# Software-pipeline reordering in the layer loop of a raw-semaphore Flamingo block: V staging depth, PE turn order, ScalarE and VectorE slot order

A Trainium2 kernel in raw Bass, reviewed for correctness before it was run.

## The reference

~~~python
import numpy as np
import jax
import jax.numpy as jnp
def _softmax(x, axis=-1):
    return jax.nn.softmax(x, axis=axis)
def _gelu(x):
    return jax.nn.gelu(x, approximate=True)
def _silu(x):
    return jax.nn.silu(x)
def _sigmoid(x):
    return jax.nn.sigmoid(x)
def _layernorm(x, axis=-1, eps=1e-05):
    m = jnp.mean(x, axis=axis, keepdims=True)
    v = jnp.var(x, axis=axis, keepdims=True)
    return (x - m) / jnp.sqrt(v + eps)
def _scatter_add(tgt, idx, src, axis=0):
    return tgt.at[idx].add(src)
def _segment_sum(src, seg, n):
    return jax.ops.segment_sum(src, seg, n)
kernel_name = 'mk_flamingo_gated_d1_seqx_r8_c8f56e'
def setup_inputs(seed: int=0):
    np.random.seed(seed)
    _w = jnp.asarray
    def _rec_inputs():
        import jax
        import jax.numpy as jnp
        _rk = jax.random.key(seed)
        x = 7.22e-05 + 1 * jax.random.normal(jax.random.fold_in(_rk, 1), (4, 512, 128), jnp.float32)
        _lenS = 512 - jax.random.randint(jax.random.fold_in(_rk, 7), (4,), 0, max(1, 512 // 4) + 1, jnp.int32)
        _lenS2 = 77 - jax.random.randint(jax.random.fold_in(_rk, 8), (4,), 0, max(1, 77 // 4) + 1, jnp.int32)
        _ctx_1024P = jax.random.normal(jax.random.fold_in(_rk, 11), (4, 16, 128), jnp.float32)
        _ctx_1024c = jax.random.dirichlet(jax.random.fold_in(_rk, 511), 0.3 * jnp.ones((16,), jnp.float32), (4, 77))
        _ctx_1024t = jnp.einsum('bsk,bkd->bsd', _ctx_1024c, _ctx_1024P)
        _ctx_1024t = _ctx_1024t * jax.lax.rsqrt(jnp.mean(jnp.square(_ctx_1024t)) + 1e-12) * 0.953939
        ctx_1024 = 4.13588e-05 + 0.999923 * (_ctx_1024t + 0.3 * jax.random.normal(jax.random.fold_in(_rk, 611), (4, 77, 128), jnp.float32))
        _g = jax.random.normal(jax.random.fold_in(_rk, 9001), (2, 1), jnp.float32)
        _g = jnp.sign(_g) * jnp.maximum(jnp.abs(_g), 1.0) + (_g == 0) * 1.0
        g_xattn = _g[0]
        g_ffn = _g[1]
        return (x, ctx_1024, g_xattn, g_ffn)
    x, ctx_1024, g_xattn, g_ffn = _rec_inputs()
    def _L0_xattn_setup():
        import jax, jax.numpy as jnp
        import numpy as np
        C = 128
        B, SQ, SKV = (4, 256, 256)
        key = jax.random.key(seed)
        ks = jax.random.split(key, 10)
        s = 1.0 / np.sqrt(C)
        return {'x': jax.random.normal(ks[0], (B, SQ, C), jnp.float32), 'content_embeddings': jax.random.normal(ks[1], (B, SKV, C), jnp.float32), 'Wq': jax.random.normal(ks[2], (C, C), jnp.float32) * s, 'bq': jnp.zeros((C,), jnp.float32), 'Wk': jax.random.normal(ks[3], (C, C), jnp.float32) * s, 'bk': jnp.zeros((C,), jnp.float32), 'Wv': jax.random.normal(ks[4], (C, C), jnp.float32) * s, 'bv': jnp.zeros((C,), jnp.float32), 'Wo': jax.random.normal(ks[5], (C, C), jnp.float32) * s, 'bo': jnp.zeros((C,), jnp.float32)}
    _L0_xattn_all = _L0_xattn_setup()
    _L0_xattn_in = {k: v for k, v in _L0_xattn_all.items() if k in ('Wq', 'bq', 'Wk', 'bk', 'Wv', 'bv', 'Wo', 'bo')}
    del _L0_xattn_all
    def _L0_ffn_setup():
        import jax, jax.numpy as jnp
        import numpy as np
        DIM = 128
        DEPTH = 6
        HEADS = 16
        DIM_HEAD = 64
        WINDOW = 32
        INNER = HEADS * DIM_HEAD
        DIM_INNER = int(DIM * 4 * 2 / 3)
        QK_SCALE = 8.0
        def shift_tokens(t):
            a, s = jnp.split(t, 2, -1)
            s = jnp.pad(s, ((0, 0), (1, 0), (0, 0)))[:, :-1]
            return jnp.concatenate([a, s], -1)
        def l2norm(t):
            return t / jnp.maximum(jnp.linalg.norm(t, axis=-1, keepdims=True), 1e-12)
        def rotate_half(x):
            x1, x2 = jnp.split(x, 2, -1)
            return jnp.concatenate([-x2, x1], -1)
        def rotary_tables(n):
            half = jnp.arange(0, DIM_HEAD, 2, dtype=jnp.float32)
            inv_freq = 1.0 / 10000.0 ** (half / DIM_HEAD)
            t = jnp.arange(n, dtype=jnp.float32)
            freqs = t[:, None] * inv_freq[None, :]
            freqs = jnp.concatenate([freqs, freqs], -1)
            base_scale = (half + 0.4 * DIM_HEAD) / (1.4 * DIM_HEAD)
            power = (t - n // 2) / (WINDOW // 2)
            scale = base_scale[None, :] ** power[:, None]
            scale = jnp.concatenate([scale, scale], -1)
            return (freqs, scale)
        def local_attention(q, k, v):
            b, h, n, d = q.shape
            w = WINDOW
            nw = n // w
            bq = q.reshape(b, h, nw, w, d)
            bk = k.reshape(b, h, nw, w, d)
            bv = v.reshape(b, h, nw, w, d)
            def look(t):
                p = jnp.pad(t, ((0, 0), (0, 0), (1, 0), (0, 0), (0, 0)))
                return jnp.concatenate([p[:, :, :nw], p[:, :, 1:]], axis=3)
            bk2, bv2 = (look(bk), look(bv))
            seq = jnp.arange(n).reshape(nw, w)
            seq_p = jnp.pad(seq, ((1, 0), (0, 0)), constant_values=-1)
            jt = jnp.concatenate([seq_p[:nw], seq_p[1:]], axis=1)
            it = seq[:, :, None]
            jb = jt[:, None, :]
            mask = (it < jb) | (it > jb + w) | (jb == -1)
            sim = jnp.einsum('bhwie,bhwje->bhwij', bq, bk2) * QK_SCALE
            sim = jnp.where(mask, -jnp.finfo(sim.dtype).max, sim)
            attn = jax.nn.softmax(sim, -1)
            out = jnp.einsum('bhwij,bhwje->bhwie', attn, bv2)
            return out.reshape(b, h, n, d)
        def attn_layer(x, Wqkv, qs, ksc, Wo):
            b, n, _ = x.shape
            qkv = x @ Wqkv
            q, k, v = jnp.split(qkv, 3, -1)
            sh = lambda t: t.reshape(b, n, HEADS, DIM_HEAD).transpose(0, 2, 1, 3)
            q, k, v = (sh(q), sh(k), sh(v))
            q = l2norm(q) * qs
            k = l2norm(k) * ksc
            freqs, scale = rotary_tables(n)
            cos, sin = (jnp.cos(freqs), jnp.sin(freqs))
            q = q * cos * scale + rotate_half(q) * sin * scale
            inv = 1.0 / scale
            k = k * cos * inv + rotate_half(k) * sin * inv
            out = local_attention(q, k, v)
            out = out.transpose(0, 2, 1, 3).reshape(b, n, INNER)
            return out @ Wo
        def ffn_layer(x, g, bln, W1, b1, W2, b2):
            mu = x.mean(-1, keepdims=True)
            var = ((x - mu) ** 2).mean(-1, keepdims=True)
            xn = (x - mu) / jnp.sqrt(var + 1e-05) * g + bln
            hg = xn @ W1 + b1
            a, gate = jnp.split(hg, 2, -1)
            return a * jax.nn.gelu(gate, approximate=False) @ W2 + b2
        key = jax.random.key(seed)
        ks = jax.random.split(key, 8)
        B, N = (2, 256)
        init = lambda k, shape: jax.random.normal(k, shape, jnp.float32) * 0.02
        return {'x': jax.random.normal(ks[0], (B, N, DIM), jnp.float32), 'Wqkv': init(ks[1], (DEPTH, DIM, 3 * INNER)), 'q_scale': jnp.ones((DEPTH, DIM_HEAD), jnp.float32), 'k_scale': jnp.ones((DEPTH, DIM_HEAD), jnp.float32), 'Wo': init(ks[2], (DEPTH, INNER, DIM)), 'ln_g': jnp.ones((DEPTH, DIM), jnp.float32), 'ln_b': jnp.zeros((DEPTH, DIM), jnp.float32), 'W1': init(ks[3], (DEPTH, DIM, 2 * DIM_INNER)), 'b1': jnp.zeros((DEPTH, 2 * DIM_INNER), jnp.float32), 'W2': init(ks[4], (DEPTH, DIM_INNER, DIM)), 'b2': jnp.zeros((DEPTH, DIM), jnp.float32)}
    _L0_ffn_all = _L0_ffn_setup()
    _L0_ffn_in = {k: v for k, v in _L0_ffn_all.items() if k in ('Wqkv', 'q_scale', 'k_scale', 'Wo', 'ln_g', 'ln_b', 'W1', 'b1', 'W2', 'b2')}
    del _L0_ffn_all
    return {'x': x, 'ctx_1024': ctx_1024, 'g_xattn': g_xattn, 'g_ffn': g_ffn, 'L0_xattn_Wq': _L0_xattn_in['Wq'], 'L0_xattn_bq': _L0_xattn_in['bq'], 'L0_xattn_Wk': _L0_xattn_in['Wk'], 'L0_xattn_bk': _L0_xattn_in['bk'], 'L0_xattn_Wv': _L0_xattn_in['Wv'], 'L0_xattn_bv': _L0_xattn_in['bv'], 'L0_xattn_Wo': _L0_xattn_in['Wo'], 'L0_xattn_bo': _L0_xattn_in['bo'], 'L0_ffn_Wqkv': _L0_ffn_in['Wqkv'], 'L0_ffn_q_scale': _L0_ffn_in['q_scale'], 'L0_ffn_k_scale': _L0_ffn_in['k_scale'], 'L0_ffn_Wo': _L0_ffn_in['Wo'], 'L0_ffn_ln_g': _L0_ffn_in['ln_g'], 'L0_ffn_ln_b': _L0_ffn_in['ln_b'], 'L0_ffn_W1': _L0_ffn_in['W1'], 'L0_ffn_b1': _L0_ffn_in['b1'], 'L0_ffn_W2': _L0_ffn_in['W2'], 'L0_ffn_b2': _L0_ffn_in['b2']}
def reference(x, ctx_1024, g_xattn, g_ffn, L0_xattn_Wq, L0_xattn_bq, L0_xattn_Wk, L0_xattn_bk, L0_xattn_Wv, L0_xattn_bv, L0_xattn_Wo, L0_xattn_bo, L0_ffn_Wqkv, L0_ffn_q_scale, L0_ffn_k_scale, L0_ffn_Wo, L0_ffn_ln_g, L0_ffn_ln_b, L0_ffn_W1, L0_ffn_b1, L0_ffn_W2, L0_ffn_b2):
    import jax
    import jax.numpy as jnp
    def _L0_xattn_ref(x, content_embeddings, Wq, bq, Wk, bk, Wv, bv, Wo, bo):
        import jax, jax.numpy as jnp
        import numpy as np
        C = 128
        B, SQ, SKV = (4, 256, 256)
        queries = x @ Wq.T + bq
        keys = content_embeddings @ Wk.T + bk
        values = content_embeddings @ Wv.T + bv
        scale = 1.0 / jnp.sqrt(jnp.asarray(C, x.dtype))
        scores = jnp.einsum('bqc,bkc->bqk', queries, keys) * scale
        attn = jax.nn.softmax(scores, axis=-1)
        attended = jnp.einsum('bqk,bkc->bqc', attn, values)
        out = x + attended
        return out @ Wo.T + bo
    def _L0_ffn_ref(x, Wqkv, q_scale, k_scale, Wo, ln_g, ln_b, W1, b1, W2, b2):
        import jax, jax.numpy as jnp
        import numpy as np
        DIM = 128
        DEPTH = 6
        HEADS = 16
        DIM_HEAD = 64
        WINDOW = 32
        INNER = HEADS * DIM_HEAD
        DIM_INNER = int(DIM * 4 * 2 / 3)
        QK_SCALE = 8.0
        def shift_tokens(t):
            a, s = jnp.split(t, 2, -1)
            s = jnp.pad(s, ((0, 0), (1, 0), (0, 0)))[:, :-1]
            return jnp.concatenate([a, s], -1)
        def l2norm(t):
            return t / jnp.maximum(jnp.linalg.norm(t, axis=-1, keepdims=True), 1e-12)
        def rotate_half(x):
            x1, x2 = jnp.split(x, 2, -1)
            return jnp.concatenate([-x2, x1], -1)
        def rotary_tables(n):
            half = jnp.arange(0, DIM_HEAD, 2, dtype=jnp.float32)
            inv_freq = 1.0 / 10000.0 ** (half / DIM_HEAD)
            t = jnp.arange(n, dtype=jnp.float32)
            freqs = t[:, None] * inv_freq[None, :]
            freqs = jnp.concatenate([freqs, freqs], -1)
            base_scale = (half + 0.4 * DIM_HEAD) / (1.4 * DIM_HEAD)
            power = (t - n // 2) / (WINDOW // 2)
            scale = base_scale[None, :] ** power[:, None]
            scale = jnp.concatenate([scale, scale], -1)
            return (freqs, scale)
        def local_attention(q, k, v):
            b, h, n, d = q.shape
            w = WINDOW
            nw = n // w
            bq = q.reshape(b, h, nw, w, d)
            bk = k.reshape(b, h, nw, w, d)
            bv = v.reshape(b, h, nw, w, d)
            def look(t):
                p = jnp.pad(t, ((0, 0), (0, 0), (1, 0), (0, 0), (0, 0)))
                return jnp.concatenate([p[:, :, :nw], p[:, :, 1:]], axis=3)
            bk2, bv2 = (look(bk), look(bv))
            seq = jnp.arange(n).reshape(nw, w)
            seq_p = jnp.pad(seq, ((1, 0), (0, 0)), constant_values=-1)
            jt = jnp.concatenate([seq_p[:nw], seq_p[1:]], axis=1)
            it = seq[:, :, None]
            jb = jt[:, None, :]
            mask = (it < jb) | (it > jb + w) | (jb == -1)
            sim = jnp.einsum('bhwie,bhwje->bhwij', bq, bk2) * QK_SCALE
            sim = jnp.where(mask, -jnp.finfo(sim.dtype).max, sim)
            attn = jax.nn.softmax(sim, -1)
            out = jnp.einsum('bhwij,bhwje->bhwie', attn, bv2)
            return out.reshape(b, h, n, d)
        def attn_layer(x, Wqkv, qs, ksc, Wo):
            b, n, _ = x.shape
            qkv = x @ Wqkv
            q, k, v = jnp.split(qkv, 3, -1)
            sh = lambda t: t.reshape(b, n, HEADS, DIM_HEAD).transpose(0, 2, 1, 3)
            q, k, v = (sh(q), sh(k), sh(v))
            q = l2norm(q) * qs
            k = l2norm(k) * ksc
            freqs, scale = rotary_tables(n)
            cos, sin = (jnp.cos(freqs), jnp.sin(freqs))
            q = q * cos * scale + rotate_half(q) * sin * scale
            inv = 1.0 / scale
            k = k * cos * inv + rotate_half(k) * sin * inv
            out = local_attention(q, k, v)
            out = out.transpose(0, 2, 1, 3).reshape(b, n, INNER)
            return out @ Wo
        def ffn_layer(x, g, bln, W1, b1, W2, b2):
            mu = x.mean(-1, keepdims=True)
            var = ((x - mu) ** 2).mean(-1, keepdims=True)
            xn = (x - mu) / jnp.sqrt(var + 1e-05) * g + bln
            hg = xn @ W1 + b1
            a, gate = jnp.split(hg, 2, -1)
            return a * jax.nn.gelu(gate, approximate=False) @ W2 + b2
        for i in range(DEPTH):
            x = attn_layer(shift_tokens(x), Wqkv[i], q_scale[i], k_scale[i], Wo[i]) + x
            x = ffn_layer(shift_tokens(x), ln_g[i], ln_b[i], W1[i], b1[i], W2[i], b2[i]) + x
        return x
    x = x + jnp.tanh(g_xattn[0]) * _L0_xattn_ref(_layernorm(x, axis=-1), ctx_1024, L0_xattn_Wq, L0_xattn_bq, L0_xattn_Wk, L0_xattn_bk, L0_xattn_Wv, L0_xattn_bv, L0_xattn_Wo, L0_xattn_bo)
    x = x + jnp.tanh(g_ffn[0]) * _L0_ffn_ref(_layernorm(x, axis=-1), L0_ffn_Wqkv, L0_ffn_q_scale, L0_ffn_k_scale, L0_ffn_Wo, L0_ffn_ln_g, L0_ffn_ln_b, L0_ffn_W1, L0_ffn_b1, L0_ffn_W2, L0_ffn_b2)
    return x
_drawn_inputs = setup_inputs
def setup_inputs(seed=0):
    import zlib
    import numpy as np
    out = dict(_drawn_inputs(seed))
    spreads = {'L0_xattn_bq': (0.0, 0.421),
     'L0_xattn_bk': (0.0, 0.8),
     'L0_xattn_bv': (0.0, 0.1),
     'L0_xattn_bo': (0.0, 0.1),
     'L0_ffn_q_scale': (1.0, 0.6),
     'L0_ffn_k_scale': (1.0, 0.6),
     'L0_ffn_ln_g': (1.0, 0.6),
     'L0_ffn_ln_b': (0.0, 0.8),
     'L0_ffn_b1': (0.0, 0.1),
     'L0_ffn_b2': (0.0, 0.1)}
    factors = {}
    for name, (base, spread) in spreads.items():
        noise = np.random.default_rng([zlib.crc32(name.encode()), seed]).standard_normal(out[name].shape)
        drawn = base * np.exp(spread * noise) if base else spread * noise
        out[name] = jnp.asarray(drawn.astype(out[name].dtype))
    for name, factor in factors.items():
        out[name] = (out[name] * factor).astype(out[name].dtype)
    return out
~~~

## The kernel before

This version passed the check below.

Parts that the change does not touch are left out, as marked.

~~~python
from contextlib import ExitStack
import numpy as np
import concourse.bass as bass
from concourse import mybir
F32 = mybir.dt.float32
BF16 = mybir.dt.bfloat16
ALU = mybir.AluOpType
ACT = mybir.ActivationFunctionType
AX = mybir.AxisListType
P = 128
B, N, C = 4, 512, 128
CTX = 77
DEPTH, HEADS, DH, WIN = 6, 16, 64, 32
INNER = HEADS * DH
DFF = 341
TPG = N // P
GROUPS = DEPTH * B
HALVES = 2
UPG = TPG * HALVES
UNITS = GROUPS * UPG
HU = HEADS // HALVES
HP = HU // 2
UW = HU * DH
NW = P // WIN
BLK = [(0, 128), (128, 128), (256, DFF - 256)]
KO = INNER // P
LN_EPS = 1e-5
NORM_MIN = 1e-12
LN_SHIFT = 2.0 ** 16
SLOTS = UNITS + 22
RINGS = 3
HALF = N // 2
VS = 6
def constants():
    f = np.float32
    half = np.arange(0, DH, 2, dtype=f)
    inv_freq = (f(1.0) / f(10000.0) ** (half / f(DH))).astype(f)
    t = np.arange(N, dtype=f)
    freqs = t[:, None] * inv_freq[None, :]
    base = (half + f(0.4 * DH)) / f(1.4 * DH)
    power = (t - f(N // 2)) / f(WIN // 2)
    scale = base[None, :] ** power[:, None]
    inv = f(1.0) / scale
    cos, sin = np.cos(freqs), np.sin(freqs)
    both = lambda a, b: np.concatenate([a, b], 1)
    qk_scale = f(8.0)
    tables = np.concatenate([
        both(cos * scale, cos * scale) * qk_scale, both(-sin * scale, sin * scale) * qk_scale,
        both(cos * inv, cos * inv), both(-sin * inv, sin * inv)], 1).astype(f)
    rope = tables.reshape(TPG, P, 4 * DH).transpose(1, 0, 2)
    ident = np.eye(P, dtype=f)
    i = np.arange(P)[:, None] % WIN
    j = np.arange(2 * WIN)[None, :]
    seen = (j >= i) & (j <= i + WIN)
    first = seen & ((np.arange(P)[:, None] >= WIN) | (j >= WIN))
    mask = np.where(np.stack([first, seen], 1), f(0.0), f(-3.0e38)).astype(f)
    return np.ascontiguousarray(rope), ident, np.ascontiguousarray(mask)
def build(nc, x_in, ctx_in, g_xattn, g_ffn, Wq, bq, Wk, bk, Wv, bv, Wo_x, bo, Wqkv, q_scale, k_scale,
          Wo, ln_g, ln_b, W1, b1, W2, b2, rope_in, mats_in, mask_in, out):
    ctx = ExitStack()
    with ctx:
        def sb(name, shape, dt=F32):
            return ctx.enter_context(nc.sbuf_tensor(name, shape, dt))
        def sem(name):
            return ctx.enter_context(nc.semaphore(name))
        QK = [ctx.enter_context(nc.psum_tensor(f"qk_bank{i}", [P, 2 * UW], F32)) for i in range(2)]
        SC_BANK = ctx.enter_context(nc.psum_tensor("sc_bank", [P, UW], F32))
        RING = [ctx.enter_context(nc.psum_tensor(f"ring_bank{i}", [P, UW], F32)) for i in range(RINGS)]
        ps = [QK[0][:, 0:UW], QK[0][:, UW:], QK[1][:, 0:UW], QK[1][:, UW:],
              SC_BANK[:, :], RING[0][:, :], RING[1][:, :], RING[2][:, :]]
        ident = sb("ident", [P, P])
        mean_w = sb("mean_w", [P, P])
        mask_f = sb("mask_f", [P, 2, 2 * WIN])
        rope = sb("rope", [P, TPG, 4 * DH])
        scales = sb("scales", [P, 2, 4 * DH])
        tables = sb("tables", [P, 2, TPG, 4 * DH])
        wqkv = sb("wqkv", [P, 2, 3 * INNER])
        wo = sb("wo", [P, 2, KO, C])
        w1 = sb("w1", [P, DFF + len(BLK) * P])
        w2 = sb("w2", [P, len(BLK), C])
        cols = sb("cols", [P, DEPTH, 9])
        b1f = sb("b1f", [P, 2, 6])
        x1 = sb("x1", [P, B * TPG, C])
        xT = sb("xT", [P, B, N + 1])
        dT = sb("dT", [P, N])
        dsq = sb("dsq", [P, N])
        xnT = sb("xnT", [P, N])
        uT = sb("uT", [P, len(BLK), N])
        rstd = sb("rstd", [P, N])
        minus_half = sb("minus_half", [P, TPG])
        sq = sb("sq", [P, 2 * UW])
        qkn = sb("qkn", [P, 2, 2 * UW])
        turned = sb("turned", [P, 2, 4, UW])
        ss = sb("ss", [P, 2 * HU])
        ssm = sb("ssm", [P, 2, 2 * HU])
        lnn = sb("lnn", [P, 2, 2 * HU])
        seed = sb("seed", [P, 2, 2 * HU])
        step = sb("step", [P, 2 * HU])
        rn = sb("rn", [P, 2, 2 * HU])
        shift_back = sb("shift_back", [P, 1])
        norm_min = sb("norm_min", [P, 2 * HU])
        qT = sb("qT", [P, 2, HP, P])
        kB = sb("kB", [P, HALVES * HP, 2, WIN + N])
        vs = sb("vs", [P, VS, 2, HP, DH])
        vw = sb("vw", [P, 2, NW, 2, HP * DH])
        pr = sb("pr", [P, 2, UW])
# ... lines 107 to 150 left out
        out_dma = sem("out_dma")
        vw_dma = [sem(f"vw_dma{i}") for i in range(2)]
        cst_ready = sem("cst_ready")
        zero_ready = sem("zero_ready")
# ... lines 155 to 232 left out
        def place(u):
            g, s = u // UPG, u % UPG
            return g, g // B, g % B, s // HALVES, s % HALVES
        def vw_count(u):
            return 16 * sum(2 * NW + (2 if v % UPG >= HALVES else 0) for v in range(u % 2, u + 1, 2))
        turns = {}
# ... lines 239 to 246 left out
        def _(pe):
# ... lines 248 to 391 left out
            def attend(u):
                if not 0 <= u < UNITS:
                    return
                i = turn("pv", u)
                pe.wait_ge(vw_dma[u % 2], vw_count(u))
                pe.wait_ge(ring_read[i % RINGS], i // RINGS)
                pe.wait_ge(*evicted("p", u))
# ... lines 399 to 420 left out
                pe.wait_ge(*evicted("o", UPG * g + UPG // 2 * (h + 1) - 1))
                for k in range(KO):
                    mm = pe.matmul(RING[i % RINGS][:, 0:HALF], wo[:, layer % 2, k, :], oT[:, k, HALF * h:HALF * (h + 1)],
                                   start=(k == 0), stop=(k == KO - 1))
                mm.then_inc(ring_made[i % RINGS], 1)
            def fold_bias(g):
                if not 0 <= g < GROUPS or g % B > 0:
                    return
                layer = g // B
                i = turn("fold", g)
                if g == 0:
                    pe.wait_ge(cols_dma, 16 * 9)
                    pe.wait_ge(w1_pad, 1)
                pe.wait_ge(w1_dma, 16 * (layer + 1))
                pe.wait_ge(ring_read[i % RINGS], i // RINGS)
                for j in range(2):
                    for k in range(3):
                        mm = pe.matmul(RING[i % RINGS][:, 3 * j + k:3 * j + k + 1], w1[:, DFF * j + k * P:DFF * j + (k + 1) * P],
                                       cols[:, layer, 1:2], start=True, stop=True)
                mm.then_inc(ring_made[i % RINGS], 1)
            def mean(g):
                if not 0 <= g < GROUPS:
                    return
                i = turn("mean", g)
                pe.wait_ge(ring_read[i % RINGS], i // RINGS)
                pe.wait_ge(*evicted("y1", g))
                pe.matmul(RING[i % RINGS][:, :], mean_w[:, :], xT[:, g % B, 0:N],
                          start=True, stop=True).then_inc(ring_made[i % RINGS], 1)
            def variance(g):
                if not 0 <= g < GROUPS:
                    return
                i = turn("var", g)
                pe.wait_ge(ring_read[i % RINGS], i // RINGS)
                pe.wait_ge(dsq_done, g + 1)
                pe.matmul(RING[i % RINGS][:, :], mean_w[:, :], dsq[:, :],
                          start=True, stop=True).then_inc(ring_made[i % RINGS], 1)
            def up(name, j, g, k):
                if not 0 <= g < GROUPS:
                    return
                i = turn(f"{name}{k}", g)
                pe.wait_ge(ring_read[i % RINGS], i // RINGS)
                pe.wait_ge(xn_done, g + 1)
                pe.matmul(RING[i % RINGS][:, :], w1[:, DFF * j + k * P:DFF * j + (k + 1) * P], xnT[:, :],
                          start=True, stop=True).then_inc(ring_made[i % RINGS], 1)
            def down(g):
                if not 0 <= g < GROUPS:
                    return
                i = turn("down", g)
                pe.wait_ge(w2_dma, 16 * 2 * (g // B + 1))
                pe.wait_ge(ring_read[i % RINGS], i // RINGS)
                pe.wait_ge(*evicted("a1", g))
                for k, (r, m) in enumerate(BLK):
                    mm = pe.matmul(RING[i % RINGS][:, :], w2[0:m, k, :], uT[0:m, k, :],
                                   start=(k == 0), stop=(k == len(BLK) - 1))
                mm.then_inc(ring_made[i % RINGS], 1)
            def transpose_out(g):
                if not GROUPS - B <= g < GROUPS:
                    return
                i = turn("out", g)
                pe.wait_ge(ring_read[i % RINGS], i // RINGS)
                pe.wait_ge(*evicted("down", g))
                for t in range(TPG):
                    mm = pe.transpose(RING[i % RINGS][:, t * P:(t + 1) * P], xnT[:, t * P:(t + 1) * P], ident[:, :])
                mm.then_inc(ring_made[i % RINGS], 1)
            for n in range(SLOTS):
                g, s = n // UPG, n % UPG
                queries_keys(n)
                values(n)
                transpose_o(n - 6)
                attend(n - 5)
                scores(n - 3)
                transpose_p(n - 4)
                if s == 0:
                    mean(g - 2)
                if s == 2:
                    fold_bias(g - 2)
                if s == 3:
                    up("gate", 1, g - 2, 0)
                    up("gate", 1, g - 2, 2)
                transpose_k(n - 2)
                if s == 1:
                    variance(g - 2)
                if s == 2:
                    project_out(g - 1, 0)
                if s == 3:
                    up("gate", 1, g - 2, 1)
                    up("a", 0, g - 2, 0)
                if s == 4:
                    up("a", 0, g - 2, 2)
                if s == 5:
                    up("a", 0, g - 2, 1)
                if s == 6:
                    project_out(g - 1, 1)
                if s == 7:
                    down(g - 2)
                if s == 0:
                    transpose_out(g - 3)
                transpose_q(n - 2)
        @block.scalar
        def _(act):
            act.wait_ge(wxT_mm, 1)
            act.activation(wxT[:, :, :].rearrange("p a c -> p (a c)"), ps[6][:, :], ACT.Copy).then_inc(wxT_ev, 1)
            act.wait_ge(ctxT_mm, 1)
            act.activation(ctxT[:, :, :].rearrange("p b s -> p (b s)"), ps[7][:, 0:B * CTX], ACT.Copy).then_inc(ctxT_ev, 1)
            act.wait_ge(cst_ready, 3)
            act.wait_ge(mats_dma, 16 * 2)
            for b in range(B):
                act.wait_ge(a_xnT, b + 1)
                act.activation(xnT_x[b], first_bank[b][:, :], ACT.Copy).then_inc(a_xnTev, 1)
                if b == 0:
                    act.wait_ge(small_dma, 16 * 6)
                    act.wait_ge(kx_mm, 1)
                    act.activation(kxT[:, :, :].rearrange("p b s -> p (b s)"), ps[7][:, 0:B * CTX], ACT.Identity,
                                   bias=bcol[:, 1:2]).then_inc(kx_ev, 1)
                    act.activation(tg[:, :], gcol[:, :], ACT.Tanh).then_inc(tanh_ready, 1)
            for b in range(B):
                act.wait_ge(a_q, b + 1)
                act.activation(q_x[b], second_bank[b][:, :], ACT.Identity, bias=bcol[:, 0:1]).then_inc(a_qev, 1)
            for b in range(B):
                act.wait_ge(a_sub, b + 1)
                act.activation(pr_x[b], pr_x[b], ACT.Exp, scale=float(C) ** -0.5).then_inc(a_exp, 1)
            for b in range(B):
                act.wait_ge(a_pT, b + 1)
                act.activation(pT_x[b][0:CTX, :], second_bank[b][0:CTX, :], ACT.Copy).then_inc(a_pTev, 1)
            for b in range(B):
                act.wait_ge(a_rT, b + 1)
                act.activation(rT_x[b], second_bank[b][:, :], ACT.Copy).then_inc(a_rTev, 1)
            for b in range(B):
                act.wait_ge(b_xT, b + 1)
                act.activation(xT[0:64, b, 0:N], second_bank[b][0:64, :], ACT.Copy).then_inc(xT_ready, 1)
                act.activation(xT[64:C, b, 1:N + 1], second_bank[b][64:C, :], ACT.Copy).then_inc(xT_ready, 1)
            act.preload_act_table_set("natural_log_exp_and_others")
            act.wait_ge(zero_ready, 2)
            def squares(u):
                if not 0 <= u < UNITS:
                    return
                act.wait_ge(ss_done, u)
                act.wait_ge(qk_mm, u + 1)
                act.activation(sq[:, :], QK[u % 2][:, :], ACT.Square).then_inc(sq_done, 1)
            def copy_v(u):
                if not 0 <= u < UNITS:
                    return
                i = turns["v", u]
                if u >= VS - 2:
                    act.wait_ge(vw_dma[u % 2], vw_count(u - VS + 2))
                act.wait_ge(ring_made[i % RINGS], i // RINGS + 1)
                act.activation(vs[:, u % VS], RING[i % RINGS][:, :].rearrange("p (k h d) -> p h k d", h=2, d=DH),
                               ACT.Copy).then_inc(ring_read[i % RINGS], 1)
            def norm_seed(u):
                if not 0 <= u < UNITS:
                    return
                act.wait_ge(ssm_done, u + 1)
                act.activation(lnn[:, u % 2, :], ssm[:, u % 2, :], ACT.Ln, scale=LN_SHIFT).then_inc(ln_done, 1)
                act.wait_ge(ln_done, u + 1)
                act.activation(seed[:, u % 2, :], lnn[:, u % 2, :], ACT.Exp, bias=shift_back[:, 0:1],
                               scale=-0.5).then_inc(seed_done, 1)
            def copy_qT(u):
                if not 0 <= u < UNITS:
                    return
                i = turns["q", u]
                act.wait_ge(score_mm, past(u - 1))
                act.wait_ge(ring_made[i % RINGS], i // RINGS + 1)
                act.activation(flat(qT[:, u % 2]), RING[i % RINGS][:, :], ACT.Copy).then_inc(ring_read[i % RINGS], 1)
            def copy_kB(u):
                if not 0 <= u < UNITS:
                    return
                g, layer, b, t, half = place(u)
                i = turns["k", u]
                act.wait_ge(ring_made[i % RINGS], i // RINGS + 1)
                for h in range(2):
                    ev = act.activation(kB[64 * h:64 * h + 64, HP * half:HP * half + HP, h, WIN + P * t:WIN + P * t + P],
                                        RING[i % RINGS][64 * h:64 * h + 64, :].rearrange("p (k q) -> p k q", q=P), ACT.Copy)
                ev.then_inc(ring_read[i % RINGS], 1)
            def fill_mask(u):
                if not 0 <= u < UNITS:
                    return
                if u == 0:
                    act.wait_ge(sc_open, 1)
                act.wait_ge(sub_done, u)
                act.activation(heads(SC_BANK[:, :]), mask_f[:, min(u % UPG // HALVES, 1), :].unsqueeze(1).to_broadcast(
                    [P, HU, 2 * WIN]), ACT.Copy).then_inc(mask_done, 1)
            def exponentials(u):
                if not 0 <= u < UNITS:
                    return
                act.wait_ge(sub_done, u + 1)
                act.activation(pr[:, u % 2, :], pr[:, u % 2, :], ACT.Exp).then_inc(exp_done, 1)
            def copy_pT(u):
                if not 0 <= u < UNITS:
                    return
                i = turns["p", u]
                if u >= 2:
                    act.wait_ge(*made("pv", u - 2))
                act.wait_ge(ring_made[i % RINGS], i // RINGS + 1)
                act.activation(flat(pT[:, u % 2]), RING[i % RINGS][:, :], ACT.Copy).then_inc(ring_read[i % RINGS], 1)
            def copy_oT(u):
                if not 0 <= u < UNITS:
                    return
                g, layer, b, t, half = place(u)
                i = turns["o", u]
                if g > 0:
                    act.wait_ge(*made(f"y{t // 2}", g - 1))
                act.wait_ge(ring_made[i % RINGS], i // RINGS + 1)
                act.activation(oT[:, HP * half:HP * half + HP, t * P:(t + 1) * P],
                               RING[i % RINGS][:, :].rearrange("p (k q) -> p k q", q=P),
                               ACT.Copy).then_inc(ring_read[i % RINGS], 1)
            def square_d(g):
                if not 0 <= g < GROUPS:
                    return
                act.wait_ge(*evicted("mean", g))
                act.activation(dsq[:, :], dT[:, :], ACT.Square).then_inc(dsq_done, 1)
            def rstd_seed(g):
                if not 0 <= g < GROUPS:
                    return
                act.wait_ge(*evicted("var", g))
                act.activation(rstd[:, :], dsq[:, :], ACT.Ln).then_inc(f_ln, 1)
                act.wait_ge(f_ln, g + 1)
                act.activation(rstd[:, :], rstd[:, :], ACT.Exp, scale=-0.5).then_inc(f_seeded, 1)
                act.wait_ge(f_seeded, g + 1)
                act.activation(xnT[:, :], rstd[:, :], ACT.Square, scale=0.5 ** 0.5).then_inc(f_half, 1)
            def gelu_table(g):
                if 0 <= g < GROUPS:
                    act.preload_act_table(ACT.Gelu)
            def exp_table(g):
                if 0 <= g < GROUPS:
                    act.preload_act_table_set("natural_log_exp_and_others")
            def gelu(g, k):
                if not 0 <= g < GROUPS:
                    return
                i, m = turns[f"gate{k}", g], BLK[k][1]
                act.wait_ge(*evicted("fold", g - g % B))
                act.wait_ge(ring_made[i % RINGS], i // RINGS + 1)
                act.activation(uT[0:m, k, :], RING[i % RINGS][0:m, :], ACT.Gelu,
                               bias=b1f[0:m, g // B % 2, 3 + k:4 + k]).then_inc(ring_read[i % RINGS], 1)
            for n in range(SLOTS):
                g, s = n // UPG, n % UPG
                copy_qT(n - 3)
                norm_seed(n - 1)
                if s == 1:
                    square_d(g - 2)
                if s == 3:
                    gelu_table(g - 2)
                copy_v(n)
                copy_oT(n - 6)
                squares(n)
                copy_pT(n - 4)
                if s == 3:
                    gelu(g - 2, 0)
                    gelu(g - 2, 2)
                copy_kB(n - 2)
                if s == 2:
                    rstd_seed(g - 2)
                if s == 3:
                    gelu(g - 2, 1)
                fill_mask(n - 2)
                if s == 3:
                    exp_table(g - 2)
                exponentials(n - 3)
        @block.vector
        def _(dve):
            dve.memset(minus_half[:, :], -0.5).then_inc(cst_ready, 1)
            dve.memset(shift_back[:, :], 0.5 * float(np.log(LN_SHIFT))).then_inc(cst_ready, 1)
            dve.memset(norm_min[:, :], NORM_MIN ** 2)
            dve.memset(mean_w[:, :], 1.0 / C).then_inc(cst_ready, 1)
            dve.memset(xT[64:C, :, 0:1], 0.0)
            dve.memset(kB[:, 0:2, :, :], 0.0).then_inc(zero_ready, 1)
            def statistics(b, src, stat):
                for t in range(TPG):
                    dve.bn_stats(stats_x[b][:, t, :], src(b, t)).then_inc(stat, 1)
                dve.wait_ge(stat, 2 * TPG * b + TPG)
                for t in range(TPG):
                    dve.bn_aggr(mv_x[b][:, t, :], stats_x[b][:, t, :]).then_inc(stat, 1)
            def normalise(b, src, dst, stat, rst, done):
                dve.wait_ge(rst, 2 * b + 2)
                dve.wait_ge(stat, 2 * TPG * b + 2 * TPG)
                for t in range(TPG):
                    dve.tensor_scalar(dst[b][:, t, :], src(b, t), mv_x[b][:, t, 0:1], rstd_x[b][:, t:t + 1],
                                      ALU.subtract, ALU.mult).then_inc(done, 1)
            row = lambda b, t: x1[:, TPG * b + t, :]
            for b in range(B + 1):
                if b < B:
                    dve.wait_ge(x_dma[b // 2], 16)
                    statistics(b, row, a_stat)
                if b > 0:
                    normalise(b - 1, row, xn_x, a_stat, a_rstd, a_xn)
            dve.wait_ge(small_dma, 16 * 6)
            dve.wait_ge(tanh_ready, 1)
            dve.tensor_scalar(bo_t, bias_x[:, 1, :], tg[:, 0:1], None, ALU.mult).then_inc(bo_ready, 1)
            for b in range(B):
                dve.wait_ge(a_sc, b + 1)
                sc = heads(first_bank[b][:, :], P)[:, :, 0:CTX]
                dve.tensor_reduce(mx_x[b], sc, AX.X, ALU.max).then_inc(a_mx, 1)
                dve.wait_ge(a_mx, b + 1)
                dve.tensor_tensor(pr_x[b], sc, spread(mx_x[b], CTX), ALU.subtract).then_inc(a_sub, 1)
            dve.wait_ge(vx_mm, 1)
            dve.tensor_tensor(vx[:, :, :], heads(ps[7][0:CTX, :], C),
                              bias_x[0:CTX, 0, :].unsqueeze(1).to_broadcast([CTX, B, C]), ALU.add).then_inc(vx_ev, 1)
            for b in range(B):
                dve.wait_ge(a_exp, b + 1)
                dve.tensor_reduce(rs_x[b], pr_x[b], AX.X, ALU.add).then_inc(a_sum, 1)
                dve.wait_ge(a_sum, b + 1)
                dve.reciprocal(rr_x[b], rs_x[b]).then_inc(a_rec, 1)
                dve.wait_ge(a_rec, b + 1)
                dve.tensor_tensor(pr_x[b], pr_x[b], spread(rr_x[b], CTX), ALU.mult).then_inc(a_pn, 1)
            for b in range(B):
                dve.wait_ge(a_att, b + 1)
                dve.wait_ge(a_xn, 4 * b + 4)
                dve.tensor_tensor(res_x[b], heads(first_bank[b][:, :], P), xn_x[b], ALU.add).then_inc(a_res, 1)
            for b in range(B + 1):
                if b < B:
                    rows = x1[:, TPG * b:TPG * (b + 1), :]
                    dve.wait_ge(a_y, b + 1)
                    dve.wait_ge(bo_added, b + 1)
                    dve.scalar_tensor_tensor(out=rows, in0=heads(first_bank[b][:, :], P), scalar=tg[:, 0:1],
                                             in1=rows, op0=ALU.mult, op1=ALU.add).then_inc(a_x1, 1)
                    dve.wait_ge(a_x1, b + 1)
                    statistics(b, row, b_stat)
                if b > 0:
                    normalise(b - 1, row, x_nat, b_stat, b_rstd, b_x)
# ... lines 739 to 779 left out
            def less_maxima(u):
# ... lines 781 to 785 left out
                dve.tensor_tensor(heads(pr[:, u % 2, :]), heads(SC_BANK[:, :]), spread(mx[:, u % 2, :], DH),
                                  ALU.subtract).then_inc(sub_done, 1)
            def sum_p(u):
                if not 0 <= u < UNITS:
                    return
# ... lines 791 to 842 left out
                dve.tensor_tensor(dsq[:, :], dsq[:, :], xnT[:, :], ALU.mult).then_inc(f_newton, 1)
                dve.wait_ge(f_newton, g + 1)
                dve.scalar_tensor_tensor(out=rstd[:, :], in0=dsq[:, :], scalar=1.5, in1=rstd[:, :],
                                         op0=ALU.subtract, op1=ALU.mult).then_inc(rstd_done, 1)
            def layer_norm(g):
                if not 0 <= g < GROUPS:
                    return
                dve.wait_ge(rstd_done, g + 1)
                dve.scalar_tensor_tensor(out=xnT[:, :], in0=dT[:, :], scalar=cols[:, g // B, 0:1], in1=rstd[:, :],
                                         op0=ALU.mult, op1=ALU.mult).then_inc(xn_done, 1)
            def gated(g, k):
                if not 0 <= g < GROUPS:
                    return
                i, m = turns[f"a{k}", g], BLK[k][1]
                dve.wait_ge(*evicted(f"gate{k}", g))
                dve.wait_ge(ring_made[i % RINGS], i // RINGS + 1)
                dve.scalar_tensor_tensor(out=uT[0:m, k, :], in0=RING[i % RINGS][0:m, :],
                                         scalar=b1f[0:m, g // B % 2, k:k + 1], in1=uT[0:m, k, :],
                                         op0=ALU.add, op1=ALU.mult).then_inc(ring_read[i % RINGS], 1)
            def add_ffn(g):
                if not 0 <= g < GROUPS:
                    return
                i, layer = turns["down", g], g // B
                low, high = xT[0:64, g % B, 0:N], xT[64:C, g % B, 1:N + 1]
                to = (xnT[0:64, :], xnT[64:C, :]) if layer == DEPTH - 1 else (low, high)
                dve.wait_ge(ring_made[i % RINGS], i // RINGS + 1)
                dve.scalar_tensor_tensor(out=to[0], in0=RING[i % RINGS][0:64, :], scalar=cols[0:64, layer, 8:9], in1=low,
                                         op0=ALU.add, op1=ALU.add)
                dve.scalar_tensor_tensor(out=to[1], in0=RING[i % RINGS][64:C, :], scalar=cols[64:C, layer, 8:9], in1=high,
                                         op0=ALU.add, op1=ALU.add).then_inc(ring_read[i % RINGS], 1)
            def finish(g):
                if not GROUPS - B <= g < GROUPS:
                    return
                i, b = turns["out", g], g % B
                rows = x1[:, TPG * b:TPG * (b + 1), :].rearrange("p t c -> p (t c)")
                dve.wait_ge(ring_made[i % RINGS], i // RINGS + 1)
                dve.scalar_tensor_tensor(out=rows, in0=RING[i % RINGS][:, :], scalar=tg[:, 1:2], in1=rows,
                                         op0=ALU.mult, op1=ALU.add).then_inc(ring_read[i % RINGS], 1)
            for n in range(SLOTS):
                g, s = n // UPG, n % UPG
                newton(n - 2)
                scale_k(n - 2)
                scale_q(n - 2)
                maxima(n - 4)
                invert_sum(n - 5)
                less_maxima(n - 4)
                if s == 1:
                    finish(g - 3)
                    centre(g - 2)
                if s == 2:
                    add_eps(g - 2)
                if s == 3:
                    add_bias(g - 2)
                if s == 5:
                    gated(g - 2, 2)
                if s == 6:
                    gated(g - 2, 1)
                sum_squares(n - 1)
                if s == 0:
                    add_ffn(g - 3)
                clamp_squares(n - 1)
                if s == 3:
                    add_attention(g - 1, 0)
                    rstd_newton(g - 2)
                if s == 7:
                    add_attention(g - 1, 1)
                if s == 4:
                    gated(g - 2, 0)
                sum_p(n - 4)
                scale_o(n - 5)
                if s == 3:
                    layer_norm(g - 2)
        @block.gpsimd
        def _(pool):
            pool.memset(cols[:, :, :], 0.0).then_inc(cols_zero, 1)
            pool.memset(w1[:, 2 * DFF:], 0.0).then_inc(w1_pad, 1)
            pool.memset(kB[:, 2:, :, :], 0.0).then_inc(zero_ready, 1)
            pool.wait_ge(cst_ready, 1)
            def inverse_roots(stat, rst):
                for b in range(B):
                    pool.wait_ge(stat, 2 * TPG * b + 2 * TPG)
                    pool.tensor_scalar(vare_x[b], mv_x[b][:, :, 1], LN_EPS, None, ALU.add).then_inc(rst, 1)
                    pool.wait_ge(rst, 2 * b + 1)
                    pool.tensor_tensor(rstd_x[b], vare_x[b], minus_half[:, 0:TPG], ALU.pow).then_inc(rst, 1)
            inverse_roots(a_stat, a_rstd)
            pool.wait_ge(cst_dma, 16)
            pool.wait_ge(scale_dma, 16 * 6)
            for t in range(TPG):
                pool.tensor_tensor(tables[:, 0, t, :], rope[:, t, :], scales[:, 0, :], ALU.mult).then_inc(table_ready, 1)
            pool.wait_ge(bo_ready, 1)
            for b in range(B):
                rows = x1[:, TPG * b:TPG * (b + 1), :]
                pool.wait_ge(a_xn, 4 * b + 4)
                pool.tensor_tensor(rows, rows, bo_t.unsqueeze(1).to_broadcast([P, TPG, C]), ALU.add).then_inc(bo_added, 1)
            inverse_roots(b_stat, b_rstd)
            pool.wait_ge(b_xT, B)
            pool.memset(free, 0.0).then_inc(vw_zero, 1)
            halves = lambda ap: ap.rearrange("p (h a d) -> p h a d", a=2, d=DH // 2)
            def turn_by_cos(u, i):
                g, layer, b, t, half = place(u)
                table = tables[:, layer % 2, t, 2 * DH * i:2 * DH * i + DH]
                return pool.tensor_tensor(heads(turned[:, u % 2, 2 * i, :]), heads(qkn[:, u % 2, i * UW:(i + 1) * UW]),
                                          table.unsqueeze(1).to_broadcast([P, HU, DH]), ALU.mult)
            def turn_by_sin(u, i):
                g, layer, b, t, half = place(u)
                table = tables[:, layer % 2, t, 2 * DH * i + DH:2 * DH * (i + 1)]
                return pool.tensor_tensor(
                    halves(turned[:, u % 2, 2 * i + 1, :]), halves(qkn[:, u % 2, i * UW:(i + 1) * UW])[:, :, ::-1, :],
                    table.rearrange("p (a d) -> p a d", a=2).unsqueeze(1).to_broadcast([P, HU, 2, DH // 2]), ALU.mult)
            def turn_q(u):
                if not 0 <= u < UNITS:
                    return
                if u >= 2:
                    pool.wait_ge(*evicted("q", u - 2))
                pool.wait_ge(qn_done, u + 1)
                turn_by_cos(u, 0).then_inc(q_turned, 1)
                turn_by_sin(u, 0).then_inc(q_turned, 1)
            def turn_k(u):
                if not 0 <= u < UNITS:
                    return
                if u >= 2:
                    pool.wait_ge(*evicted("k", u - 2))
                if u % (UPG * B) == 0:
                    pool.wait_ge(table_ready, TPG * (u // (UPG * B) + 1))
                pool.wait_ge(kn_done, u + 1)
                turn_by_cos(u, 1).then_inc(k_turned, 1)
                turn_by_sin(u, 1).then_inc(k_turned, 1)
            def sum_q(u):
                if not 0 <= u < UNITS:
                    return
                pool.wait_ge(q_turned, 2 * u + 2)
                q = turned[:, u % 2, 0, :]
                pool.tensor_tensor(q, q, turned[:, u % 2, 1, :], ALU.add).then_inc(q_summed, 1)
            def sum_k(u):
                if not 0 <= u < UNITS:
                    return
                pool.wait_ge(k_turned, 2 * u + 2)
                k = turned[:, u % 2, 2, :]
                pool.tensor_tensor(k, k, turned[:, u % 2, 3, :], ALU.add).then_inc(k_summed, 1)
            def next_table(g):
                if not 0 <= g < GROUPS - B:
# ... lines 984 to 998 left out
        def _(sp):
# ... lines 1000 to 1040 left out
            def v_copies(u):
                if not 0 <= u < UNITS:
                    return
                k, s = u % 2, u % UPG
                src = vs[:, u % VS]
                rows = lambda ap: ap.rearrange("p a d -> p (a d)")
                if u == 0:
# ... lines 1048 to 1051 left out
                for h in range(2):
                    for w in range(NW):
                        if w > 0:
                            sp.dma_start(vw[64 * h:64 * h + 64, k, w, h, :],
                                         rows(src[WIN * (w - 1):WIN * (w + 1), h])).then_inc(vw_dma[k], 16)
                            continue
                        sp.dma_start(vw[64 * h + WIN:64 * h + 64, k, w, h, :],
                                     rows(src[0:WIN, h])).then_inc(vw_dma[k], 16)
                        if s >= HALVES:
                            sp.dma_start(vw[64 * h:64 * h + WIN, k, w, h, :],
                                         rows(vs[P - WIN:P, (u - 2) % VS, h])).then_inc(vw_dma[k], 16)
            def next_projections(g):
                if not 0 <= g < GROUPS - B:
# ... lines 1065 to 1101 left out
_INS = ["x", "ctx_1024", "g_xattn", "g_ffn", "L0_xattn_Wq", "L0_xattn_bq", "L0_xattn_Wk", "L0_xattn_bk", "L0_xattn_Wv",
        "L0_xattn_bv", "L0_xattn_Wo", "L0_xattn_bo", "L0_ffn_Wqkv", "L0_ffn_q_scale", "L0_ffn_k_scale", "L0_ffn_Wo",
        "L0_ffn_ln_g", "L0_ffn_ln_b", "L0_ffn_W1", "L0_ffn_b1", "L0_ffn_W2", "L0_ffn_b2"]
def kernel(**inputs):
# ... lines 1106 to 1113 left out
    for name, a in given:
        arrays[f"in_{name}_dram"] = a
        args.append(nc.dram_tensor(f"in_{name}_dram", a.shape, _mybir.dt.from_np(a.dtype), kind="ExternalInput").ap())
    out = nc.dram_tensor("out_0_dram", (B, N, C), _mybir.dt.float32, kind="ExternalOutput").ap()
# ... lines 1118 to 1121 left out
~~~

## The change

The change loosens the steady-state pipeline of the local-attention and FFN loop. The V staging buffer gains a seventh slot, so copying V out of PSUM waits on window copies one unit further back. On the tensor engine, attention-times-V and the scores go ahead of the previous unit's output transpose. ScalarE serves the ring banks before it takes the squares of Q and K, and in the slot that feeds the FFN, VectorE issues the layer norm before the softmax row sum.

~~~diff
--- before.py
+++ after.py
@@ -29,9 +29,9 @@
 LN_SHIFT = 2.0 ** 16
 SLOTS = UNITS + 22
 RINGS = 3
 HALF = N // 2
-VS = 6
+VS = 7
 def constants():
     f = np.float32
     half = np.arange(0, DH, 2, dtype=f)
     inv_freq = (f(1.0) / f(10000.0) ** (half / f(DH))).astype(f)
@@ -485,11 +485,11 @@
             for n in range(SLOTS):
                 g, s = n // UPG, n % UPG
                 queries_keys(n)
                 values(n)
-                transpose_o(n - 6)
                 attend(n - 5)
                 scores(n - 3)
+                transpose_o(n - 6)
                 transpose_p(n - 4)
                 if s == 0:
                     mean(g - 2)
                 if s == 2:
@@ -561,9 +561,9 @@
                 if not 0 <= u < UNITS:
                     return
                 i = turns["v", u]
                 if u >= VS - 2:
-                    act.wait_ge(vw_dma[u % 2], vw_count(u - VS + 2))
+                    act.wait_ge(vw_dma[(u - VS + 2) % 2], vw_count(u - VS + 2))
                 act.wait_ge(ring_made[i % RINGS], i // RINGS + 1)
                 act.activation(vs[:, u % VS], RING[i % RINGS][:, :].rearrange("p (k h d) -> p h k d", h=2, d=DH),
                                ACT.Copy).then_inc(ring_read[i % RINGS], 1)
             def norm_seed(u):
@@ -660,14 +660,14 @@
                 if s == 3:
                     gelu_table(g - 2)
                 copy_v(n)
                 copy_oT(n - 6)
-                squares(n)
                 copy_pT(n - 4)
                 if s == 3:
                     gelu(g - 2, 0)
                     gelu(g - 2, 2)
                 copy_kB(n - 2)
+                squares(n)
                 if s == 2:
                     rstd_seed(g - 2)
                 if s == 3:
                     gelu(g - 2, 1)
@@ -907,12 +907,14 @@
                 if s == 7:
                     add_attention(g - 1, 1)
                 if s == 4:
                     gated(g - 2, 0)
-                sum_p(n - 4)
+                if s != 3:
+                    sum_p(n - 4)
                 scale_o(n - 5)
                 if s == 3:
                     layer_norm(g - 2)
+                    sum_p(n - 4)
         @block.gpsimd
         def _(pool):
             pool.memset(cols[:, :, :], 0.0).then_inc(cols_zero, 1)
             pool.memset(w1[:, 2 * DFF:], 0.0).then_inc(w1_pad, 1)
~~~

## The check

The check is the build for the chip, then a run in the instruction-level simulator with its race detector on. The run must end, and the outputs must be finite and agree with the reference within bounds. The ways it can end:

A. it passes
B. a data race: two accesses to the same memory (SBUF, PSUM or DRAM) that nothing orders, a PSUM bank conflict among them
C. a semaphore race: a wait that different increments can meet, or an increment or clear that is not ordered with a wait and can change what the wait sees
D. deadlock or hang: instructions wait on each other for ever, whether the build finds the cycle, the simulator stops, or the run times out
E. NaN or inf turns up in an output or on the way
F. wrong values: finite, but they differ from the reference by more than the check allows
G. a read of memory that was never written or still holds another tile's data, or an access out of bounds
H. the build refuses the kernel: no space, an operand or instruction that the hardware rules do not allow, or a check of the builder such as low-precision accumulation
I. the chip stops the program with an error

## The review, before the run

**V staging (`VS = 7`).** `copy_v(u)` overwrites the slot of unit u-7.
- That slot is read by `v_copies(u-7)` and, through `vs[P - WIN:P, (u - 2) % VS, h]`, by `v_copies(u-5)`. The required wait is therefore on u-5, which is `u - VS + 2`.
- u-5 has the opposite parity to u. The old index `u % 2` would now name the wrong semaphore, and `vw_dma[(u - VS + 2) % 2]` corrects it. `vw_count(u-5)` sums that same parity, so it also covers u-7.
- Counts: unit 0 issues 2·4 = 8 DMAs, hence 128. Units with `s >= HALVES` add 2, matching the loop.
- First trip: u=5 waits for unit 0, which is harmless. u=7 waits for unit 2, the last reader of slot 0.
- Ambiguity: unit u-3 shares the semaphore with u-5. Its copies overwrite the `vw` slot that `attend(u-5)` reads, and `attend(u-5)` waits for the full count. The v_copies guard is in elided lines, but the old kernel needed the same order.

**Ring order on PE.** `turns` is filled in PE program order, so bank indices follow the new order. A slot runs v, pv(n-5), o(n-6), p(n-4), extras, q(n-2), and each turn waits for the reader three turns back.
- pv now waits for the turn two before the previous slot's end. That is out/k at s=1, var at s=2, y0 at s=3, a0 at s=4, a2 at s=5, a1 at s=6, y1 at s=7 and down at s=0.
- Their VectorE readers (`finish`, `add_eps`, `add_attention`, `gated`, `add_ffn`) all precede `scale_o(n-5)` in that slot. When the turn is k, ScalarE read it a slot earlier. No cycle.
- o now waits for `copy_qT(n-3)`, first in ScalarE's slot n. That needs ScalarE's slot n-1 to end, hence `less_maxima(n-4)`, which needs scores from PE slot n-1. No cycle.
- The first turn after p (mean, fold, gate0 or k) now waits for `scale_o(n-5)`. VectorE work before it needs only earlier PE slots, pv(n-5), ScalarE slot n-1 and GpSimd's turns of earlier units.
- The second turn after p waits for `copy_oT(n-6)`, which precedes `copy_pT` on ScalarE, matching PE's o before p.
- `project_out` looks up `evicted("o", …)` for turns assigned one slot earlier, so the dictionary lookup still works.
- `scores(n-3)` still precedes `transpose_k(n-2)`, so `copy_kB`'s implied order behind old score reads holds.

**`squares(n)` later.** At the head of slot n, `norm_seed(n-1)` already waits for `clamp_squares(n-1)`, so `ss_done >= n` is normally met by then. Its consumer, `sum_squares(n)`, sits in VectorE slot n+1. Nothing in `copy_pT`, `copy_kB` or gelu needs it. Square already ran after `gelu_table` at s=3, so table use is unchanged.

**`sum_p` later at s=3.** It runs once per unit and in unit order. `invert_sum(n-4)` is in slot n+1, and `less_maxima(n-2)`, the next writer of that `pr` slot, is in slot n+2. `scale_o(n-5)` uses an older reciprocal. gate0 gets its normalised input sooner.

**Space.** One more slot costs 2048 bytes per partition. The visible tensors plus inferred `pT` (4 KiB) and `oT` (16 KiB) come to about 205.6 KB with six slots. The Trainium skill's SBUF page gives about 208 KiB (212,992 bytes) usable. A 4 KiB normalised-output buffer would make it about 211.8 KB with seven slots, before small tensors. It should fit if the phase-A tensors are aliased, but the listing does not settle it.

**Least trust.** First is the SBUF total. Second is the elided destination of `scale_o`. If it were single-buffered and relied on `transpose_o(u-1)` preceding `attend(u)` on PE, the swap would remove that order. With two buffers, `transpose_o(u-2)` runs a whole PE slot earlier and remains ordered.

Numerics are untouched: no operand, function or accumulation order changes.

Chances: A 84%, B 5%, C 1%, D 3%, E 0.5%, F 0.5%, G 1%, H 5%, I 0%.

Forecast: A

## The result

The version passed the check. It also gave the right result on a Trainium2 chip.

## An earlier try

An earlier version of this change was refused by the build:

~~~text
AssertionError: ran out of SBUF while allocating tensor oT (dt.float32[128, 8, 512]); need 16384B, have 15296B (base=214048, top=229344)
  line 1120, in kernel: build(nc, *args, out)
  line 109, in build: oT = sb("oT", [P, KO, N])
  line 63, in sb: return ctx.enter_context(nc.sbuf_tensor(name, shape, dt))
~~~

From that version to this one:

~~~diff
--- before.py
+++ after.py
@@ -24,19 +24,19 @@
 NW = P // WIN
 BLK = [(0, 128), (128, 128), (256, DFF - 256)]
 KO = INNER // P
 LN_EPS = 1e-5
 NORM_MIN = 1e-12
 LN_SHIFT = 2.0 ** 16
 SLOTS = UNITS + 22
 RINGS = 3
 HALF = N // 2
-VS = 8
+VS = 7
 def constants():
     f = np.float32
     half = np.arange(0, DH, 2, dtype=f)
     inv_freq = (f(1.0) / f(10000.0) ** (half / f(DH))).astype(f)
     t = np.arange(N, dtype=f)
     freqs = t[:, None] * inv_freq[None, :]
     base = (half + f(0.4 * DH)) / f(1.4 * DH)
     power = (t - f(N // 2)) / f(WIN // 2)
     scale = base[None, :] ** power[:, None]
@@ -556,19 +556,19 @@
                     return
                 act.wait_ge(ss_done, u)
                 act.wait_ge(qk_mm, u + 1)
                 act.activation(sq[:, :], QK[u % 2][:, :], ACT.Square).then_inc(sq_done, 1)
             def copy_v(u):
                 if not 0 <= u < UNITS:
                     return
                 i = turns["v", u]
                 if u >= VS - 2:
-                    act.wait_ge(vw_dma[u % 2], vw_count(u - VS + 2))
+                    act.wait_ge(vw_dma[(u - VS + 2) % 2], vw_count(u - VS + 2))
                 act.wait_ge(ring_made[i % RINGS], i // RINGS + 1)
                 act.activation(vs[:, u % VS], RING[i % RINGS][:, :].rearrange("p (k h d) -> p h k d", h=2, d=DH),
                                ACT.Copy).then_inc(ring_read[i % RINGS], 1)
             def norm_seed(u):
                 if not 0 <= u < UNITS:
                     return
                 act.wait_ge(ssm_done, u + 1)
                 act.activation(lnn[:, u % 2, :], ssm[:, u % 2, :], ACT.Ln, scale=LN_SHIFT).then_inc(ln_done, 1)
                 act.wait_ge(ln_done, u + 1)
~~~

## Which parts matter

Each of these was run through the same check:

- the change without its part at lines 33 to 33 (from `VS = 6`) of the kernel before: passed the check
- the change without its part at lines 489 to 492 (from `transpose_o(n - 6)`) of the kernel before: passed the check
- the change without its part at lines 565 to 565 (from `act.wait_ge(vw_dma[u % 2], vw_count(u - VS + 2))`) of the kernel before: passed the check

## Why

**V staging, the wait.** With `VS = 7`, `copy_v(u)` overwrites the slot of unit u-7. Two units copy out of that slot: u-7 itself, and u-5 through `rows(vs[P - WIN:P, (u - 2) % VS, h])`. The wait must therefore cover u-5, which is `u - VS + 2`.

At u=7 the wait is on `vw_dma[0]` for `vw_count(2)`, which is 16·(8+10) = 288. Units 0 and 2 add exactly that. `copy_v(6)` waits on `vw_dma[1]` for 128, which is unit 1. An even `VS` makes u and `u - VS + 2` share a parity, so the old index `u % 2` was right for 6 and also for the 8 of the earlier try. An odd `VS` breaks that, and the new index repairs it.

**The run with the old index.** That run kept `VS = 7` with `vw_dma[u % 2]`, and it passed.
- Units 2j and 2j+1 add equal counts, so each threshold is a sum that whole units on the other semaphore also make, and the run did not hang.
- For even u the wait covers only u-6, but `copy_v(u-1)` had already waited through u-5.
- For odd u it covers u-4 on the other semaphore. At u=7 that is units 1 and 3, and `copy_v(6)` then covers only unit 0.

No printed line makes that write wait for unit 2's own count. Whether a left-out line does, or the detector treats SP's copies as ordered, is not settled. The run shows only that this check did not need the new index.

**Space.** The earlier try with `VS = 8` stopped at `oT`: it needed 16384 bytes and had 15296, so it was short by 1088. One slot is 2·4·64·4 = 2048 bytes. With seven slots the base becomes 212000, `oT` ends at 228384, and 960 bytes remain below the top of 229344. One more slot is all it takes to be refused.

**PE order.** A slot now takes ring turns v, pv, o, p. The turn after p reuses pv's bank, so it waits for VectorE's `scale_o(n-5)` in the same slot. Going by the slot order, since most of these VectorE functions lie in left-out lines, what VectorE issues before `scale_o(n-5)` needs PE turns of earlier slots, GpSimd's turns of earlier units or ScalarE work of slot n-1 at the latest, and `scale_o(n-5)` needs the pv turn that PE has already issued. On that reading PE does not wait for something that stands behind its own wait, and the run ended.

The o turn waits for `copy_qT(n-3)`, which heads ScalarE's slot. ScalarE takes `copy_oT` before `copy_pT`, and PE issues o before p. Runs with and without this part passed.

**ScalarE order.** At s=3, `squares(n)` now stands behind two gelus and `copy_kB`. The gelus need PE's gate turns, and those need VectorE's `layer_norm`. Earlier in that VectorE slot stands `sum_squares(n-1)`, whose input is `squares(n-1)` from ScalarE's slot before. If that slot held `sum_squares(n)` instead, it would wait for `squares(n)`, which stands behind gelu, which stands behind `layer_norm`: a cycle. That variant was not run.

**VectorE order.** At s=3, `sum_p(n-4)` runs after `layer_norm`. Its reader, `invert_sum`, takes that unit in the next slot. `if s != 3:` and the later call together issue it once per unit, in unit order.

The `squares` and `sum_p` moves were not run separately. The guards inside `v_copies` lie partly in left-out lines, and `scale_o` and most of VectorE's other loop functions lie there wholly or in part. For those, the evidence is the passing run.

## On a chip

The version also gave the right result on a Trainium2 chip. The Trainium skill's page on DMA says completions from one issuing engine are not FIFO, so the passing run with the old semaphore index would not by itself show that index to be safe on a chip. No chip run of that variant is shown.

## The review in hindsight

The forecast was right. The step that carried the V staging was "The required wait is therefore on u-5", checked with the first trips and the DMA counts. The ring walk named the reader three turns back for pv, o and the first two turns after p, and found no cycle, which the runs agree with.

The review said the old index "would now name the wrong semaphore". That reading is sound, but it did not ask what the wrong wait would still cover. Equal counts for units 2j and 2j+1 show that, for even u, it and the wait of `copy_v(u-1)` together still cover u-5. The run without that line passed.

Space was rightly ranked as least certain. The guess of "about 211.8 KB with seven slots" agrees with the build message if the printed base counts about 16 KiB of reserved space, which is inferred. The real margin after `oT` is 960 bytes.

## What to carry to other kernels

When a ring's depth changes between even and odd, recheck every semaphore chosen by `u % 2`: the index must follow the unit being waited for. Count the bytes of each added slot against the whole allocation, since here one slot of 2048 bytes decided between fitting and a refusal. After reordering turns on a shared bank ring, list the reader of each turn's bank again and place it in its engine's program order. A variant that passes with a doubtful wait shows only that the check did not need the corrected one.
